# State-space convolution feeding a top-4 mixture of experts with shared expert

A Trainium2 kernel in Tile, and a series of changes to it. Each change is traced through the code, then its result is given.

The kernel builds per-head convolution kernels from complex exponentials, stores them as `kd` rows in DRAM and reads them back as shifted strips for the matmuls of `convolve`. Eight blocks of four heads are convolved, masked by length, transposed into `yT`, gated and routed, and the rows with their expert weights go to `y_rows`. The shared expert then runs over the same blocks, while the generator `slots` sorts token-expert pairs into at most 143 tiles of 128 rows, longest first within each expert. The last part is a software pipeline: `gather` fetches rows, `tokens` transposes them, `inner` and `outer`, with the transpose `turn` between them, apply weights from an eight-place ring, and an accumulating scatter adds to `out`. Tile's access tracking and slot releases order most of this; manual dependencies and marks order the ring loads and the scatters.

## The inputs

The reference program's inputs, by name, type and shape:

~~~text
x: float32 [128, 32, 512]
itok_B_78_3631: int32 [128]
L0_cond_log_dt: float32 [32]
L0_cond_C: float32 [32, 64, 2]
L0_cond_log_A_real: float32 [32, 64]
L0_cond_A_imag: float32 [32, 64]
L0_cond_D: float32 [32]
L0_ffn_gate_w: float32 [16, 512]
L0_ffn_bias: float32 [16]
L0_ffn_Wg: float32 [16, 256, 512]
L0_ffn_Wu: float32 [16, 256, 512]
L0_ffn_Wd: float32 [16, 512, 256]
L0_ffn_Sg: float32 [256, 512]
L0_ffn_Su: float32 [256, 512]
L0_ffn_Sd: float32 [512, 256]
~~~

## The kernel

This version passes the check below.

~~~python
import math
from contextlib import ExitStack
import numpy as np
import concourse.bass as bass
import concourse.tile as tile
from concourse import mybir
from concourse.masks import make_identity
from concourse._compat import with_exitstack
F32 = mybir.dt.float32
BF16 = mybir.dt.bfloat16
F16 = mybir.dt.float16
I32 = mybir.dt.int32
AF = mybir.ActivationFunctionType
ALU = mybir.AluOpType
AX = mybir.AxisListType
PSUM = bass.MemoryType.PSUM
SYNC = mybir.DependencyInfo(mybir.DependencyClass.Sync, mybir.DependencyReason.DATA)
P = 128
B, H, L, N = 128, 32, 512, 64
E, TOPK, I = 16, 4, 256
KT = L // P
IT = I // P
HB = 4
NB = H // HB
RB = 2
TB = HB * P
NC2 = H * N // P
PAD = P
YW = L + E
R = 8
SPARE = 16
ONE_HOTS = 32
AHEAD = 4
NT = (B * H * TOPK - E) // P + E
NT_MIN = B * H * TOPK // P
WSZ = 2 * KT * I + IT * L
TWO_PI = 2.0 * math.pi
C1 = 6.28125
C2 = math.floor((TWO_PI - C1) * 2.0**20) / 2.0**20
C3 = TWO_PI - C1 - C2
LN2_1 = 45426.0 / 65536.0
LN2_2 = math.log(2.0) - LN2_1
SERIES = [1.0 / math.factorial(n) for n in range(7, 0, -1)]
LA, LB = 32, 16
ROUND = 1.5 * 2.0**23
@with_exitstack
def ssm_moe_kernel(
    ctx: ExitStack,
    tc: tile.TileContext,
    x: bass.AP,
    x_t: bass.AP,
    length: bass.AP,
    log_dt: bass.AP,
    c_ri: bass.AP,
    log_a: bass.AP,
    a_imag: bass.AP,
    d_skip: bass.AP,
    gate_w: bass.AP,
    bias: bass.AP,
    w_all: bass.AP,
    out: bass.AP,
):
    nc = tc.nc
    WD = 2 * KT * I
    const = ctx.enter_context(tc.tile_pool(name="const", bufs=1))
    big = ctx.enter_context(tc.tile_pool(name="big", bufs=1))
    xp = ctx.enter_context(tc.tile_pool(name="xp", bufs=2))
    fp = ctx.enter_context(tc.tile_pool(name="fp", bufs=2))
    sp = ctx.enter_context(tc.tile_pool(name="sp", bufs=2))
    d1 = ctx.enter_context(tc.tile_pool(name="d1", bufs=1, space=bass.MemoryType.DRAM))
    ps_m = ctx.enter_context(tc.tile_pool(name="ps_m", bufs=2, space=PSUM))
    ps_g = ctx.enter_context(tc.tile_pool(name="ps_g", bufs=2, space=PSUM))
    ps_u = ctx.enter_context(tc.tile_pool(name="ps_u", bufs=2, space=PSUM))
    ps_o = ctx.enter_context(tc.tile_pool(name="ps_o", bufs=2, space=PSUM))
    conv = ctx.enter_context(ExitStack())
    ks1 = conv.enter_context(tc.tile_pool(name="ks1", bufs=1))
    yp = conv.enter_context(tc.tile_pool(name="yp", bufs=2))
    def small(name, shape, src, dtype=F32):
        t = const.tile(shape, dtype, tag=name, name=name)
        nc.sync.dma_start(out=t, in_=src)
        return t
    logs = const.tile([P, 2, NC2], F32, tag="logs", name="logs")
    for j in range(2):
        nc.sync.dma_start(
            out=logs[j * N : (j + 1) * N, 0, :], in_=log_dt[j].partition_broadcast(N)
        )
    nc.sync.dma_start(out=logs[:, 1, :], in_=log_a)
    aim = small("aim", [P, NC2], a_imag)
    cc = small("cc", [P, 2, NC2], c_ri)
    dsk = const.tile([LA, H, LB], F32, tag="dsk", name="dsk")
    nc.gpsimd.memset(dsk, 0.0)
    nc.sync.dma_start(out=dsk[LA - 1 : LA, :, LB - 1], in_=d_skip)
    len_row_i = small("len_row_i", [P, B], length.partition_broadcast(P), I32)
    len_col_i = small("len_col_i", [P, 1], length.unsqueeze(1), I32)
    bias_b = small("bias_b", [P, E], bias.partition_broadcast(P))
    gw = small("gw", [P, KT, E], gate_w)
    store = big.tile([P, 3 * WSZ + KT * H * P], F32, tag="store", name="store")
    yT = store[:, 2 * WSZ : 2 * WSZ + KT * H * P].rearrange(
        "p (n k t) -> p n k t", n=NB, k=KT
    )
    w_sh = store[:, 2 * WSZ + KT * H * P :]
    ring_flat = store[:, : R * WSZ]
    y_rows = d1.tile([B * H, YW], F32, tag="y_rows", name="y_rows")
    y_bh = y_rows.rearrange("(b h) w -> b h w", h=H)
    out_bh = out[: B * H, :].rearrange("(b h) l -> b h l", h=H)
    def load_xt(tb):
        t = xp.tile([P, KT, HB, P], F32, tag="x", name=f"xt{tb}")
        nc.sync.dma_start(out=t, in_=x_t[tb])
        return t
    def load_x(tb, name):
        t = xp.tile([P, HB, L], F32, tag="x", name=f"{name}{tb}")
        nc.sync.dma_start(out=t, in_=x[:, tb * HB : (tb + 1) * HB, :])
        return t
    ident = const.tile([P, P], F32, tag="ident", name="ident")
    make_identity(nc, ident)
    def iota(name, pattern, base, mult=0, shape=None):
        t = const.tile(shape or [P, pattern[0][1]], F32, tag=name, name=name)
        nc.gpsimd.iota(
            t,
            pattern,
            base=base,
            channel_multiplier=mult,
            allow_small_or_imprecise_dtypes=True,
        )
        return t
    lpos = iota("lpos", [[-1, L]], L - 1)
    cpos = iota("cpos", [[1, P]], 0)
    tpos = iota("tpos", [[1, NT]], 0)
    epos = iota("epos", [[1, E]], 0)
    ppos = iota("ppos", [[0, 1]], 0, 1)
    lab = const.tile([P, LA + LB], F32, tag="lab", name="lab")
    for part, n, step in ((lab[:, :LA], LA, LB), (lab[:, LA:], LB, 1)):
        nc.gpsimd.iota(
            part,
            [[-step, n]],
            base=step * (n - 1),
            channel_multiplier=0,
            allow_small_or_imprecise_dtypes=True,
        )
    half_pi = const.tile([P, 1], F32, tag="half_pi", name="half_pi")
    nc.gpsimd.memset(half_pi, math.pi / 2)
    ones = const.tile([P, P], BF16, tag="ones", name="ones")
    nc.gpsimd.memset(ones, 1.0)
    upto = const.tile([E, E], BF16, tag="upto", name="upto")
    nc.gpsimd.memset(upto, 1.0)
    nc.gpsimd.affine_select(
        out=upto,
        in_=upto,
        compare_op=ALU.is_ge,
        fill=0.0,
        base=0,
        pattern=[[1, E]],
        channel_multiplier=-1,
    )
    less = const.tile([E, P], BF16, tag="less", name="less")
    nc.gpsimd.memset(less, -float(KT - 1))
    run_on = const.tile([P, E, H], F32, tag="run_on", name="run_on")
    nc.gpsimd.memset(run_on, 1.0)
    nc.gpsimd.memset(run_on[:, :, 0:1], 0.0)
    run_e = const.tile([P, RB * HB, E], F32, tag="run_e", name="run_e")
    nc.gpsimd.memset(run_e, 1.0)
    nc.gpsimd.memset(run_e[:, :, 0:1], 0.0)
    def ptile(name):
        return const.tile([P, NC2], F32, tag=name, name=name)
    def reduce_angle(r, k):
        nc.vector.tensor_scalar(k, r, 1.0 / TWO_PI, ROUND, ALU.mult, ALU.add)
        nc.vector.tensor_scalar(k, k, ROUND, None, ALU.subtract)
        for part in (C1, C2, C3):
            nc.vector.scalar_tensor_tensor(r, k, -part, r, ALU.mult, ALU.add)
        nc.vector.tensor_scalar(r, r, -math.pi, math.pi, ALU.max, ALU.min)
    def exp_parts(v, q, k, s):
        nc.vector.tensor_scalar(v, v, -87.0, 88.0, ALU.max, ALU.min)
        nc.vector.tensor_scalar(k, v, 1.0 / math.log(2.0), ROUND, ALU.mult, ALU.add)
        nc.vector.tensor_scalar(k, k, ROUND, None, ALU.subtract)
        for part in (LN2_1, LN2_2):
            nc.vector.scalar_tensor_tensor(v, k, -part, v, ALU.mult, ALU.add)
        nc.vector.tensor_scalar(q, v, SERIES[0], None, ALU.mult)
        for c in SERIES[1:]:
            nc.vector.scalar_tensor_tensor(q, q, c, v, ALU.add, ALU.mult)
        nc.vector.tensor_scalar(s, k, 127.0, 2.0**23, ALU.add, ALU.mult)
    def exp_into(dst, v, name):
        shape = list(v.shape)
        k, q = (ks1.tile(shape, F32, tag=f"exp_{t}", name=f"{name}_{t}") for t in "kq")
        s = ks1.tile(shape, I32, tag="exp_s", name=f"{name}_s")
        exp_parts(v, q, k, s)
        nc.vector.scalar_tensor_tensor(dst, q, 1.0, s.bitcast(F32), ALU.add, ALU.mult)
    NX = LA + LB
    CHUNKS = ((0, 2), (2, 4), (6, 4), (10, 6))
    NMAX = max(n for _, n in CHUNKS)
    WMAX = NMAX * NX
    def wide(name, w, dtype=F32, most=WMAX):
        return ks1.tile([P, most], dtype, tag=name, name=f"{name}{w}")[:, :w]
    dn = const.tile([P, 2, NC2], F32, tag="dn", name="dn")
    exp_into(dn.rearrange("p a c -> p (a c)"), logs.rearrange("p a c -> p (a c)"), "dn")
    dt, nar = dn[:, 0, :], dn[:, 1, :]
    dta_r, dta_i = ptile("dta_r"), ptile("dta_i")
    nc.vector.scalar_tensor_tensor(dta_r, nar, -1.0, dt, ALU.mult, ALU.mult)
    nc.vector.tensor_mul(dta_i, aim, dt)
    f_r = ks1.tile([P, NC2, 2, LB], F32, tag="f_r", name="f_r")
    f_i = ks1.tile([P, NC2, 2, LB], F32, tag="f_i", name="f_i")
    nc.gpsimd.memset(f_r, 0.0)
    nc.gpsimd.memset(f_i, 0.0)
    zero = const.tile([2 * NMAX, PAD], F32, tag="zero", name="zero")
    nc.gpsimd.memset(zero, 0.0)
    def waves(c0, n, lead):
        w = lead + n * NX
        v, r, k, q = (wide(t, w) for t in ("wv", "wr", "wk", "wq"))
        s, mag = wide("ws", w, I32), wide("wm", w)
        def pairs(t):
            return t[:, lead:].rearrange("p (c x) -> p c x", x=NX)
        by_l = lab.unsqueeze(1).to_broadcast([P, n, NX])
        nc.vector.tensor_mul(
            pairs(r), by_l, dta_i[:, c0 : c0 + n].unsqueeze(2).to_broadcast([P, n, NX])
        )
        nc.gpsimd.tensor_mul(
            pairs(v), by_l, dta_r[:, c0 : c0 + n].unsqueeze(2).to_broadcast([P, n, NX])
        )
        if lead:
            nc.vector.tensor_copy(r[:, :lead], dta_i)
            nc.vector.tensor_copy(v[:, :lead], dta_r)
        reduce_angle(r, k)
        nc.vector.scalar_tensor_tensor(k, r, -1.0, r, ALU.mult, ALU.max)
        nc.scalar.activation(k, k, AF.Sin, bias=half_pi, scale=-1.0)
        half = None
        if lead:
            half = ptile("half")
            nc.scalar.activation(half, r[:, :lead], AF.Sin, scale=0.5)
        nc.scalar.activation(r, r, AF.Sin)
        exp_parts(v, q, wide("we", w), s)
        s = s.bitcast(F32)
        nc.vector.scalar_tensor_tensor(mag, q, 1.0, s, ALU.add, ALU.mult)
        return tuple(pairs(t) for t in (mag, k, r)), (mag, q, s, r, half)
    first, (mag, q, s, r, half) = waves(*CHUNKS[0], NC2)
    t0, t1, t2, t3 = (ptile(f"t{i}") for i in range(4))
    ex, em1, er, ei = mag[:, :NC2], ptile("em1"), ptile("er"), ptile("ei")
    nc.vector.tensor_mul(t1, q[:, :NC2], s[:, :NC2])
    nc.vector.scalar_tensor_tensor(em1, s[:, :NC2], -1.0, t1, ALU.add, ALU.add)
    nc.vector.tensor_mul(t0, half, half)
    nc.vector.scalar_tensor_tensor(t0, t0, -2.0, ex, ALU.mult, ALU.mult)
    nc.vector.tensor_add(er, t0, em1)
    nc.vector.tensor_mul(ei, ex, r[:, :NC2])
    c_r, c_i = cc[:, 0, :], cc[:, 1, :]
    nr, ni = ptile("nr"), ptile("ni")
    nc.vector.tensor_mul(t0, c_r, er)
    nc.vector.tensor_mul(t1, c_i, ei)
    nc.vector.tensor_sub(nr, t0, t1)
    nc.vector.tensor_mul(t0, c_r, ei)
    nc.vector.tensor_mul(t1, c_i, er)
    nc.vector.tensor_add(ni, t0, t1)
    rd, m0, m1 = ptile("rd"), ptile("m0"), ptile("m1")
    nc.gpsimd.tensor_mul(m0, nar, nar)
    nc.gpsimd.tensor_mul(m1, aim, aim)
    nc.gpsimd.tensor_add(m0, m0, m1)
    nc.vector.reciprocal(rd, m0)
    nc.vector.tensor_mul(t0, ni, aim)
    nc.vector.tensor_mul(t1, nr, nar)
    nc.vector.tensor_sub(t0, t0, t1)
    nc.vector.tensor_mul(t2, ni, nar)
    nc.vector.tensor_mul(t3, nr, aim)
    nc.vector.tensor_add(t2, t2, t3)
    ct_r, ct_i = ptile("ct_r"), ptile("ct_i")
    nc.vector.scalar_tensor_tensor(ct_r, t0, 2.0, rd, ALU.mult, ALU.mult)
    nc.vector.scalar_tensor_tensor(ct_i, t2, 2.0, rd, ALU.mult, ALU.mult)
    kd_of, strip = {}, {}
    def kernels(c0, n, mag, cos, sin):
        cs = slice(c0, c0 + n)
        for j in range(2):
            rows = slice(j * N, (j + 1) * N)
            nc.vector.tensor_mul(f_r[rows, cs, j, :], cos[rows, :, LA:], mag[rows, :, LA:])
            nc.gpsimd.tensor_mul(f_i[rows, cs, j, :], sin[rows, :, LA:], mag[rows, :, LA:])
        shape = [P, n, LA]
        e_r, e_i, g_r, g_i, g_t = (
            wide(t, n * LA, most=NMAX * LA).rearrange("p (c a) -> p c a", a=LA)
            for t in ("ge_r", "ge_i", "gg_r", "gg_i", "gg_t")
        )
        nc.vector.tensor_mul(e_r, cos[:, :, :LA], mag[:, :, :LA])
        nc.gpsimd.tensor_mul(e_i, sin[:, :, :LA], mag[:, :, :LA])
        by_r = ct_r[:, cs].unsqueeze(2).to_broadcast(shape)
        by_i = ct_i[:, cs].unsqueeze(2).to_broadcast(shape)
        nc.vector.tensor_mul(g_r, e_r, by_r)
        nc.gpsimd.tensor_mul(g_t, e_i, by_i)
        nc.vector.tensor_add(g_r, g_r, g_t)
        nc.vector.tensor_mul(g_i, e_r, by_i)
        nc.gpsimd.tensor_mul(e_i, e_i, by_r)
        nc.vector.tensor_sub(g_i, g_i, e_i)
        pk = ps_o.tile([P, n, 2 * LB], F32, tag="o", name=f"pk{c0}")
        for c in range(n):
            for g, f in ((g_r, f_r), (g_i, f_i)):
                nc.tensor.matmul(
                    pk[:LA, c, :],
                    lhsT=g[:, c, :],
                    rhs=f[:, c0 + c, :, :].rearrange("p j b -> p (j b)"),
                    start=(f is f_r),
                    stop=(f is f_i),
                )
        krow = ks1.tile([LA, 2 * NMAX, LB], F32, tag="krow", name=f"krow{c0}")[:, : 2 * n, :]
        nc.vector.tensor_add(
            krow,
            pk[:LA, :, :].rearrange("a c (j b) -> a (c j) b", j=2),
            dsk[:, 2 * c0 : 2 * (c0 + n), :],
        )
        kd = d1.tile([2 * n, L + PAD], F32, tag=f"kd{c0}", name=f"kd{c0}")
        nc.sync.dma_start(out=kd[:, L:], in_=zero[: 2 * n, :])
        nc.sync.dma_start(out=kd[:, :L].rearrange("h (a b) -> a h b", a=LA), in_=krow)
        for h in range(2 * c0, 2 * (c0 + n)):
            kd_of[h] = kd[h - 2 * c0 : h - 2 * c0 + 1, :]
    def kernel_strip(tb):
        s = ks1.tile([P, HB, L], F32, tag="strip", name=f"strip{tb}", bufs=2)
        each = 1 if tb == 0 else HB
        for q in range(0, HB, each):
            kd = kd_of[tb * HB + q]
            nc.sync.dma_start(
                out=s[:, q : q + each, :],
                in_=bass.AP(kd.tensor, kd.offset, [[1, P], [PAD + L, each], [1, L]]),
            )
        strip[tb] = s
    kernels(*CHUNKS[0], *first)
    kernel_strip(0)
    len_col = const.tile([P, 1], F32, tag="len_col", name="len_col")
    nc.vector.tensor_copy(len_col, len_col_i)
    key_row = const.tile([P, B], F32, tag="key_row", name="key_row")
    nc.vector.tensor_copy(key_row, len_row_i)
    key_col = const.tile([P, 1], F32, tag="key_col", name="key_col")
    for key, raw, own in ((key_row, key_row, cpos), (key_col, len_col, ppos)):
        nc.vector.tensor_scalar(key, raw, 0.0, float(L), ALU.max, ALU.min)
        nc.vector.scalar_tensor_tensor(key, key, float(P), own, ALU.mult, ALU.subtract)
    longer = const.tile([P, B], BF16, tag="longer", name="longer")
    nc.vector.tensor_scalar(longer, key_row, key_col, None, ALU.is_lt)
    reach = const.tile([P, KT], BF16, tag="reach", name="reach")
    nc.vector.memset(reach, 1.0)
    for n in range(1, KT):
        nc.vector.tensor_scalar(
            reach[:, n : n + 1], len_col, float(n * P), None, ALU.is_gt
        )
    within = const.tile([P, L], F32, tag="within", name="within")
    nc.vector.tensor_scalar(within, lpos, len_col, None, ALU.is_lt)
    def convolve(tb, q, xt, yb):
        h = tb * HB + q
        py = ps_g.tile([P, L], F32, tag="g", name=f"py{h}")
        for jt in range(KT):
            nc.tensor.matmul(
                py[:, : L - jt * P],
                lhsT=xt[:, jt, q, :],
                rhs=strip[tb][:, q, jt * P :],
                start=(jt == 0),
                stop=(jt == KT - 1),
            )
        nc.vector.tensor_mul(yb[:, q, :L], py, within)
        pt = ps_u.tile([P, KT, P], F32, tag="u", name=f"pt{h}")
        for kt in range(KT):
            nc.tensor.transpose(pt[:, kt, :], yb[:, q, kt * P : (kt + 1) * P], ident)
        nc.scalar.copy(yT[:, tb, :, q * P : (q + 1) * P], pt)
    sel = const.tile([P, E, H], F32, tag="sel", name="sel")
    choice = const.tile([P, H, E], F32, tag="choice", name="choice")
    pgs = {}
    def gates(tb):
        if tb % RB == 0:
            pgs[tb // RB] = ps_o.tile([P, 512], F32, tag="o", name=f"pg{tb}")
        pg = pgs[tb // RB]
        for q in range(HB):
            h = tb * HB + q
            n = h % (RB * HB)
            for lt in range(KT):
                nc.tensor.matmul(
                    pg[:, n * E : (n + 1) * E],
                    lhsT=yT[:, tb, lt, q * P : (q + 1) * P],
                    rhs=gw[:, lt, :],
                    start=(lt == 0),
                    stop=(lt == KT - 1),
                )
    def route(rb):
        nh = RB * HB
        hs = slice(rb * nh, (rb + 1) * nh)
        def stile(name, shape=(nh, E)):
            return sp.tile([P, *shape], F32, tag=name, name=f"{name}{rb}")
        def flat(t):
            return t.rearrange("p h e -> p (h e)")
        def over_e(t):
            return t.to_broadcast([P, nh, E])
        s, neg = stile("s"), stile("neg", (nh * E,))
        nc.vector.tensor_scalar(neg, pgs[rb][:, : nh * E], -1.0, None, ALU.mult)
        exp_into(neg, neg, f"sig{rb}")
        nc.vector.tensor_scalar(neg, neg, 1.0, None, ALU.add)
        nc.vector.reciprocal(flat(s), neg)
        nc.vector.tensor_add(s, s, bias_b.unsqueeze(1).to_broadcast([P, nh, E]))
        top = stile("top", (nh, 8))
        for n in range(nh):
            nc.vector.max(top[:, n, :], s[:, n, :])
        last = top[:, :, TOPK - 1 : TOPK]
        above, same, nth, free = stile("above"), stile("same"), stile("nth"), stile("free", (nh, 1))
        nc.vector.tensor_tensor(above, s, over_e(last), ALU.is_gt)
        nc.vector.tensor_tensor(same, s, over_e(last), ALU.is_equal)
        heads_run = run_e[:, :nh, :]
        nc.vector.tensor_tensor_scan(
            flat(nth), flat(heads_run), flat(same), 0.0, ALU.mult, ALU.add
        )
        nc.vector.tensor_reduce(free[:, :, 0], above, AX.X, ALU.add)
        nc.vector.tensor_scalar(free, free, -1.0, float(TOPK), ALU.mult, ALU.add)
        nc.vector.tensor_tensor(nth, nth, over_e(free), ALU.is_le)
        nc.vector.tensor_mul(same, same, nth)
        nc.vector.tensor_add(above, above, same)
        nc.vector.tensor_copy(sel[:, :, hs].rearrange("p e h -> p h e"), above)
        nc.vector.tensor_tensor_scan(
            flat(nth), flat(heads_run), flat(above), 0.0, ALU.mult, ALU.add
        )
        nc.vector.tensor_mul(choice[:, hs, :], nth, above)
        nc.vector.tensor_mul(s, s, above)
        tot = stile("tot", (nh, 1))
        nc.vector.tensor_reduce(tot[:, :, 0], s, AX.X, ALU.add)
        nc.vector.tensor_scalar(tot, tot, 1e-20, None, ALU.add)
        nc.vector.reciprocal(free, tot)
        cw = stile("cw")
        nc.vector.tensor_mul(cw, s, over_e(free))
        nc.sync.dma_start(out=y_bh[:, hs, L:], in_=cw)
    last = [None]
    def shared(tb):
        xb = load_x(tb, "xr")
        z = fp.tile([P, IT, TB], F32, tag="z", name=f"z{tb}")
        for it in range(IT):
            pg = ps_g.tile([P, TB], F32, tag="g", name=f"g{tb}_{it}")
            pu = ps_u.tile([P, TB], F32, tag="u", name=f"u{tb}_{it}")
            for ps, w0 in ((pg, 0), (pu, I)):
                for kt in range(KT):
                    c0 = kt * 2 * I + w0 + it * P
                    nc.tensor.matmul(
                        ps,
                        lhsT=w_sh[:, c0 : c0 + P],
                        rhs=yT[:, tb, kt, :],
                        start=(kt == 0),
                        stop=(kt == KT - 1),
                    )
            sg = fp.tile([P, TB], F32, tag="sg", name=f"sg{tb}_{it}")
            nc.scalar.activation(sg, pg, AF.Silu)
            nc.vector.tensor_mul(z[:, it, :], sg, pu)
        for q in range(HB):
            po = ps_o.tile([P, L], F32, tag="o", name=f"o{tb}_{q}")
            for it in range(IT):
                c0 = WD + it * L
                nc.tensor.matmul(
                    po,
                    lhsT=z[:, it, q * P : (q + 1) * P],
                    rhs=w_sh[:, c0 : c0 + L],
                    start=(it == 0),
                    stop=(it == IT - 1),
                )
            last[0] = nc.vector.tensor_add(xb[:, q, :], po, xb[:, q, :])
        return nc.sync.dma_start(out=out_bh[:, tb * HB : (tb + 1) * HB, :], in_=xb)
    def ctile(name, shape, dtype=F32):
        return cst.tile(shape, dtype, tag=name, name=name)
    def floor_div(out_, in_, by, n):
        nc.vector.tensor_scalar(
            out_, in_, 1.0 / by, -(by - 1) / (2.0 * by), ALU.mult, ALU.add
        )
        nc.vector.tensor_scalar(out_, out_, ROUND, None, ALU.add)
        nc.vector.tensor_scalar(out_, out_, ROUND, None, ALU.subtract)
    made = {}
    def slots():
        cnt = ctile("cnt", [P, E], BF16)
        cnt_f = ctile("cnt_f", [P, E])
        nc.vector.tensor_reduce(cnt_f, sel, AX.X, ALU.add)
        nc.vector.tensor_copy(cnt, cnt_f)
        yield
        pe = ps_m.tile([E, KT], F32, tag="m", name="pe")
        nc.tensor.matmul(pe, lhsT=cnt, rhs=reach, start=True, stop=True)
        many = ctile("many", [E, KT])
        nc.vector.tensor_copy(many, pe)
        nu, nu_b = ctile("nu", [E, 2]), ctile("nu_b", [E, 2], BF16)
        ntl, used = nu[:, 0:1], nu[:, 1:2]
        nc.vector.tensor_scalar(ntl, many[:, 0:1], float(P - 1), None, ALU.add)
        floor_div(ntl, ntl, P, 1)
        nc.vector.tensor_scalar(used, ntl, 0.0, None, ALU.is_gt)
        nc.vector.tensor_copy(nu_b, nu)
        pt = ps_m.tile([E, 2], F32, tag="m", name="pt_e")
        nc.tensor.matmul(pt, lhsT=upto, rhs=nu_b, start=True, stop=True)
        ends = ctile("ends", [E, 2])
        nc.vector.tensor_copy(ends, pt)
        tend, uend = ends[:, 0:1], ends[:, 1:2]
        tstart = ctile("tstart", [E, 1])
        nc.vector.tensor_sub(tstart, tend, ntl)
        first_slot = ctile("first_slot", [E, E], BF16)
        nc.vector.tensor_scalar(
            first_slot, ident[:E, :E], tstart, float(P), ALU.mult, ALU.mult
        )
        base = ps_m.tile([P, E], F32, tag="m", name="base")
        nc.tensor.matmul(base, lhsT=longer, rhs=cnt, start=True, stop=False)
        nc.tensor.matmul(base, lhsT=ones[:E, :], rhs=first_slot, start=False, stop=True)
        pos = ctile("pos", [P, E, H])
        nc.vector.tensor_tensor_scan(
            pos.rearrange("p e h -> p (e h)"),
            run_on.rearrange("p e h -> p (e h)"),
            sel.rearrange("p e h -> p (e h)"),
            0.0,
            ALU.mult,
            ALU.add,
        )
        nc.vector.tensor_sub(pos, pos, sel)
        nc.vector.tensor_add(pos, pos, base.unsqueeze(2).to_broadcast([P, E, H]))
        slot = ctile("slot", [P, TOPK, H])
        pick = ctile("pick", [P, H, E])
        for k in range(TOPK):
            nc.vector.scalar_tensor_tensor(
                pick, choice, float(k + 1), pos.rearrange("p e h -> p h e"), ALU.is_equal, ALU.mult
            )
            nc.vector.tensor_reduce(slot[:, k, :], pick, AX.X, ALU.add)
        stl, srow = ctile("stl", [P, TOPK, H]), ctile("srow", [P, TOPK, H])
        floor_div(stl, slot, P, TOPK * H)
        nc.vector.scalar_tensor_tensor(srow, stl, -float(P), slot, ALU.mult, ALU.add)
        t_e = tpos[:E, :]
        marks = ctile("marks", [E, KT + 1, NT], BF16)
        upto_n = ctile("upto_n", [E, KT - 1])
        nc.vector.tensor_scalar(
            upto_n, many[:, 1:], 1.0 / P, tstart, ALU.mult, ALU.add
        )
        nc.vector.tensor_scalar(marks[:, 0, :], t_e, tend, None, ALU.is_ge)
        nc.vector.tensor_scalar(marks[:, KT, :], t_e, tstart, None, ALU.is_lt)
        for n in range(1, KT):
            nc.vector.tensor_scalar(
                marks[:, n, :], t_e, upto_n[:, n - 1 : n], None, ALU.is_lt
            )
        used_b = ctile("used_b", [E, P], BF16)
        nc.vector.tensor_scalar(used_b, ones[:E, :], used, None, ALU.mult)
        pr = ps_m.tile([P, 3, NT], F32, tag="m", name="pr")
        nc.tensor.matmul(pr[:, 0, :], lhsT=ones[:E, :], rhs=marks[:, 0, :], start=True, stop=True)
        nc.tensor.matmul(pr[:, 1, :], lhsT=used_b, rhs=marks[:, 0, :], start=True, stop=True)
        for n in range(1, KT):
            nc.tensor.matmul(
                pr[:, 2, :], lhsT=ones[:E, :], rhs=marks[:, n, :], start=(n == 1), stop=False
            )
        nc.tensor.matmul(pr[:, 2, :], lhsT=less, rhs=marks[:, KT, :], start=False, stop=True)
        rows3 = ctile("rows3", [P, 3, NT])
        nc.scalar.copy(rows3, pr)
        num = rows3[:, 1, :]
        ntk = ctile("ntk", [P, NT], I32)
        nc.vector.tensor_scalar(ntk, rows3[:, 2, :], 1.0, None, ALU.add)
        texp = ctile("texp", [P, NT])
        nc.vector.tensor_scalar(texp, rows3[:, 0, :], float(E - 1), None, ALU.min)
        nc.vector.tensor_scalar(
            marks[:, 1, :], num[:E, :], float(R - 1), uend, ALU.add, ALU.is_ge
        )
        nc.vector.tensor_scalar(marks[:, 2, : R - 1], t_e[:, : R - 1], uend, None, ALU.is_ge)
        pl = ps_m.tile([P, 2, NT], F32, tag="m", name="pl")
        nc.tensor.matmul(pl[:, 0, :], lhsT=ones[:E, :], rhs=marks[:, 1, :], start=True, stop=True)
        nc.tensor.matmul(
            pl[:, 1, : R - 1], lhsT=ones[:E, :], rhs=marks[:, 2, : R - 1], start=True, stop=True
        )
        lexp, lexp0 = ctile("lexp", [1, NT], I32), ctile("lexp0", [1, R - 1], I32)
        nc.vector.tensor_scalar(lexp, pl[:1, 0, :], float(E - 1), None, ALU.min)
        nc.vector.tensor_scalar(lexp0, pl[:1, 1, : R - 1], float(E - 1), None, ALU.min)
        def trow(name, dtype=F32):
            return ctile(name, [1, NT], dtype)
        def mod_r(dst, src, add):
            nc.vector.tensor_scalar(
                dst, src, 1.0 / R, add / R - (R - 1) / (2.0 * R), ALU.mult, ALU.add
            )
            nc.vector.tensor_scalar(dst, dst, ROUND, None, ALU.add)
            nc.vector.tensor_scalar(dst, dst, ROUND, -float(R), ALU.subtract, ALU.mult)
            nc.vector.scalar_tensor_tensor(dst, src, float(add), dst, ALU.add, ALU.add)
        place, first = trow("place"), trow("first")
        woff, loff, load = trow("woff", I32), trow("loff", I32), trow("load", I32)
        mod_r(place, num[:1, :], 0)
        nc.vector.tensor_scalar(woff, place, float(WSZ), None, ALU.mult)
        mod_r(place, num[:1, :], R - 1)
        nc.vector.tensor_scalar(loff, place, float(WSZ), None, ALU.mult)
        nc.vector.memset(first, 1.0)
        nc.vector.tensor_tensor(first[:, 1:], num[:1, 1:], num[:1, : NT - 1], ALU.is_gt)
        nc.vector.scalar_tensor_tensor(
            load, pl[:1, 0, :], float(E), first, ALU.is_lt, ALU.mult
        )
        fresh = trow("fresh", I32)
        nc.vector.tensor_copy(fresh, first)
        full = trow("full", I32)
        nc.vector.tensor_scalar(full, rows3[:1, 0, :], float(E), None, ALU.is_lt)
        made.update(
            texp=texp, woff=woff, load=load, loff=loff, lexp=lexp, lexp0=lexp0, ntk=ntk, fresh=fresh, full=full
        )
        yield
        HALF = B * H // 2
        tok = ctile("tok", [P, H])
        nc.gpsimd.iota(
            tok,
            [[1, H]],
            base=-HALF,
            channel_multiplier=H,
            allow_small_or_imprecise_dtypes=True,
        )
        nc.vector.scalar_tensor_tensor(tok, tok, 0.0, tok, ALU.is_ge, ALU.add)
        cpos_h, tpos_h = ctile("cpos_h", [P, P], F16), ctile("tpos_h", [P, NT], F16)
        nc.vector.tensor_copy(cpos_h, cpos)
        nc.vector.tensor_copy(tpos_h, tpos)
        pa = ps_m.tile([P, NT], F32, tag="m", name="pa")
        n = 0
        for h in range(H):
            for k in range(TOPK):
                rows = sp.tile([P, P], F16, tag="rows", name=f"rows{h}_{k}", bufs=4)
                cols = sp.tile([P, NT], F16, tag="cols", name=f"cols{h}_{k}", bufs=4)
                nc.vector.tensor_scalar(
                    rows, cpos_h, srow[:, k, h : h + 1], None, ALU.is_equal
                )
                nc.vector.tensor_scalar(
                    cols,
                    tpos_h,
                    stl[:, k, h : h + 1],
                    tok[:, h : h + 1],
                    ALU.is_equal,
                    ALU.mult,
                )
                nc.tensor.matmul(
                    pa, lhsT=rows, rhs=cols, start=(n == 0), stop=(n == H * TOPK - 1)
                )
                n += 1
                if n % ONE_HOTS == 0 and n < H * TOPK:
                    yield
        empty, row, late = ctile("empty", [P, NT]), ctile("row", [P, NT]), ctile("late", [P, NT])
        get, put = ctile("get", [P, NT], I32), ctile("put", [P, NT], I32)
        nc.vector.tensor_scalar(empty, pa, 0.0, None, ALU.is_equal)
        nc.vector.tensor_scalar(late, pa, 0.0, None, ALU.is_gt)
        nc.vector.scalar_tensor_tensor(row, pa, float(HALF), late, ALU.add, ALU.subtract)
        nc.vector.tensor_copy(get, row)
        spare = ctile("spare", [P, SPARE, SPARE])
        nc.gpsimd.iota(
            spare,
            [[0, SPARE], [P, SPARE]],
            base=B * H - HALF,
            channel_multiplier=1,
            allow_small_or_imprecise_dtypes=True,
        )
        nc.vector.tensor_mul(empty, empty, spare.rearrange("p a b -> p (a b)")[:, :NT])
        nc.vector.tensor_add(put, empty, row)
        made.update(get=get, put=put)
        yield
    xb = load_xt(0)
    nc.sync.dma_start(out=w_sh, in_=w_all[E])
    chunk_at = {0: CHUNKS[1], 2: CHUNKS[2], HB + 1: CHUNKS[3]}
    for tb in range(NB):
        yb = yp.tile([P, HB, L], F32, tag="yb", name=f"yb{tb}")
        x_next = load_xt(tb + 1) if tb + 1 < NB else None
        for q in range(HB):
            convolve(tb, q, xb, yb)
            if tb * HB + q in chunk_at:
                c0, n = chunk_at[tb * HB + q]
                kernels(c0, n, *waves(c0, n, 0)[0])
            if q == 0 and tb + 1 < NB:
                kernel_strip(tb + 1)
        nc.scalar.dma_start(out=y_bh[:, tb * HB : (tb + 1) * HB, :L], in_=yb)
        gates(tb)
        if tb % RB == RB - 1:
            route(tb // RB)
        xb = x_next
    conv.close()
    cst = ctx.enter_context(tc.tile_pool(name="cst", bufs=1))
    gp = ctx.enter_context(tc.tile_pool(name="gp", bufs=2))
    def dep(of, on, why):
        tc.add_manual_dep(of.ins, on.ins.name, SYNC, reason=why)
    def load_expert(e, dst, cond=None):
        return nc.sync.dma_start(
            out=dst, in_=w_all[bass.ds(e, 1)].rearrange("o p w -> p (o w)"), cond=cond
        )
    def homes(pool, tag, shape, n):
        return [pool.tile(shape, F32, tag=tag, name=f"{tag}_{i}", bufs=n) for i in range(n)]
    def at(tiles, t):
        return tiles[t % len(tiles)]
    yg = homes(gp, "yg", [P, YW], AHEAD + 2)
    def gather(t):
        nc.gpsimd.indirect_dma_start(
            out=at(yg, t),
            out_offset=None,
            in_=y_rows[:, :],
            in_offset=bass.IndirectOffsetOnAxis(ap=made["get"][:, t : t + 1], axis=0),
        )
    def free_after(j):
        last = (max(j - 1, 0) * WSZ - 1) // (KT * TB)
        return min(last, NB - 1)
    adds, making = [], slots()
    loads = []
    gathered = 0
    next(making)
    for tb in range(NB):
        adds.append(shared(tb))
        next(making, None)
        while "get" in made and gathered < AHEAD:
            gather(gathered)
            gathered += 1
        while "lexp0" in made and len(loads) < R - 1 and free_after(len(loads)) <= tb:
            j = len(loads)
            e = nc.sync.value_load(made["lexp0"][0:1, j : j + 1], min_val=0, max_val=E - 1)
            loads.append(load_expert(e, ring_flat[:, j * WSZ : (j + 1) * WSZ]))
    put, texp, woff, load, loff, lexp, ntk, fresh, full = (
        made[t] for t in "put texp woff load loff lexp ntk fresh full".split()
    )
    w0s, k_ts = {}, {}
    yt = homes(gp, "yt", [P, KT, P], 2)
    wts = homes(gp, "wt", [P, 1], 4)
    junks = homes(gp, "junk", [P, E], 2)
    sgs = homes(gp, "sgt", [P, I], 2)
    zs = homes(gp, "zt", [P, I], 2)
    zts = homes(gp, "zT", [P, IT, P], 2)
    obs = homes(gp, "ob", [P, L], 3)
    p_t, p_gu = homes(ps_m, "m", [P, KT, P], 2), homes(ps_g, "g", [P, 2 * I], 2)
    p_z, p_o = homes(ps_u, "u", [P, IT, P], 2), homes(ps_o, "o", [P, L], 2)
    marks = {}
    def by_tiles(k_t, some):
        with tc.If(k_t > 2) as many:
            with tc.If(k_t > 3) as all4:
                some(4)
            with all4.Else():
                some(3)
        with many.Else():
            with tc.If(k_t > 1) as two:
                some(2)
            with two.Else():
                some(1)
    def tokens(t):
        pt = at(p_t, t)
        def transposes(n):
            for q in range(KT - n, KT):
                nc.tensor.transpose(pt[:, q, :], at(yg, t)[:, q * P : (q + 1) * P], ident)
        if t < len(p_t):
            transposes(KT)
        else:
            by_tiles(k_ts[t], transposes)
        nc.scalar.copy(at(yt, t), pt)
        weight = nc.vector.scalar_tensor_tensor(
            at(junks, t),
            epos,
            texp[:, t : t + 1],
            at(yg, t)[:, L:],
            ALU.is_equal,
            ALU.mult,
            accum_out=at(wts, t),
        )
        if t == 0:
            dep(weight, last[0], "VectorE is not to wait for a gather within the shared expert")
    def in_ring(t, mm):
        for other in loads[t + 1 :]:
            tc.declare_no_dep(mm.ins, other.ins, reason="another place of the ring")
        dep(mm, loads[t], "the tile's expert")
    def registers(t):
        w0s[t] = nc.tensor.value_load(
            woff[0:1, t : t + 1], min_val=0, max_val=(R - 1) * WSZ
        )
        k_ts[t] = nc.tensor.value_load(ntk[0:1, t : t + 1], min_val=1, max_val=KT)
    def inner(t):
        pgu = at(p_gu, t)
        def products(n):
            for q in range(KT - n, KT):
                mm = nc.tensor.matmul(
                    pgu,
                    lhsT=at(yt, t)[:, q, :],
                    rhs=ring_flat[:, bass.ds(w0s[t] + q * 2 * I, 2 * I)],
                    start=(q == KT - n),
                    stop=(q == KT - 1),
                )
                in_ring(t, mm)
        by_tiles(k_ts[t], products)
        sg = at(sgs, t)
        nc.scalar.activation(sg, pgu[:, :I], AF.Silu)
        nc.vector.scalar_tensor_tensor(
            at(zs, t), pgu[:, I:], at(wts, t), sg, ALU.mult, ALU.mult
        )
    def turn(t):
        for it in range(IT):
            nc.tensor.transpose(
                at(p_z, t)[:, it, :], at(zs, t)[:, it * P : (it + 1) * P], ident
            )
        nc.vector.tensor_copy(at(zts, t), at(p_z, t))
    def outer(t):
        po = at(p_o, t)
        for it in range(IT):
            mm = nc.tensor.matmul(
                po,
                lhsT=at(zts, t)[:, it, :],
                rhs=ring_flat[:, bass.ds(w0s[t] + WD + it * L, L)],
                start=(it == 0),
                stop=(it == IT - 1),
            )
            in_ring(t, mm)
        ob = at(obs, t)
        nc.vector.tensor_copy(ob, po)
        add = nc.gpsimd.indirect_dma_start(
            out=out,
            out_offset=bass.IndirectOffsetOnAxis(ap=put[:, t : t + 1], axis=0),
            in_=ob,
            in_offset=None,
            compute_op=ALU.add,
        )
        dep(add, marks[t], "the rows it adds to")
        for other in adds:
            tc.declare_no_dep(add.ins, other.ins, reason="other rows, or behind the mark")
        adds.append(add)
    def order(t):
        new = nc.sync.value_load(fresh[0:1, t : t + 1], min_val=0, max_val=1)
        with tc.If(new > 0):
            wait = nc.sync.nop()
            for other in adds:
                dep(wait, other, "the rows they add to")
        marks[t] = nc.sync.nop()
    with tc.manual_schedule(engines=None):
        registers(0)
        def turn_of(step):
            if step + AHEAD < NT:
                gather(step + AHEAD)
            else:
                nc.gpsimd.nop()
            if step >= 2:
                order(step - 2)
                turn(step - 2)
            if step < NT:
                tokens(step)
            if 1 <= step <= NT:
                inner(step - 1)
            if step >= 2:
                outer(step - 2)
            if step + 1 < NT:
                registers(step + 1)
            if 1 <= step < NT:
                t = step - 1
                e = nc.sync.value_load(lexp[0:1, t : t + 1], min_val=0, max_val=E - 1)
                to = nc.sync.value_load(loff[0:1, t : t + 1], min_val=0, max_val=(R - 1) * WSZ)
                go = nc.sync.value_load(load[0:1, t : t + 1], min_val=0, max_val=1)
                ld = load_expert(e, ring_flat[:, bass.ds(to, WSZ)], go)
                for other in loads:
                    tc.declare_no_dep(ld.ins, other.ins, reason="another place of the ring")
                loads.append(ld)
        for step in range(NT_MIN + 2):
            turn_of(step)
        def rest(step):
            if step == NT + 2:
                return
            _, (some,) = nc.values_load_multi_w_load_instructions(
                full[0:1, step - 2 : step - 1], min_val=0, max_val=1
            )
            with tc.If(some > 0):
                turn_of(step)
                rest(step + 1)
        rest(NT_MIN + 2)
def _laid_out(inputs):
    a = {k: np.asarray(v) for k, v in inputs.items()}
    wg, wu, wd = (
        np.concatenate([a[f"L0_ffn_W{k}"], a[f"L0_ffn_S{k}"][None]], axis=0) for k in "gud"
    )
    rows = E + 1
    wg, wu = (
        w[..., ::-1].reshape(rows, I, KT, P).transpose(0, 3, 2, 1) for w in (wg, wu)
    )
    wgu = np.concatenate([wg, wu], axis=3).reshape(rows, P, KT * 2 * I)
    wd = wd.reshape(rows, L, IT, P).transpose(0, 3, 2, 1).reshape(rows, P, IT * L)
    laid = {
        "x": a["x"],
        "x_t": a["x"].reshape(B, NB, HB, KT, P).transpose(1, 4, 3, 2, 0),
        "length": a["itok_B_78_3631"],
        "log_dt": a["L0_cond_log_dt"].reshape(NC2, 2).T,
        "c_ri": a["L0_cond_C"].reshape(NC2, P, 2).transpose(1, 2, 0),
        "log_a": a["L0_cond_log_A_real"].reshape(NC2, P).T,
        "a_imag": a["L0_cond_A_imag"].reshape(NC2, P).T,
        "d_skip": a["L0_cond_D"].reshape(1, H),
        "gate_w": a["L0_ffn_gate_w"][:, ::-1].reshape(E, KT, P).transpose(2, 1, 0),
        "bias": a["L0_ffn_bias"],
        "w_all": np.concatenate([wgu, wd], axis=2),
    }
    return {k: np.ascontiguousarray(v) for k, v in laid.items()}
def kernel(**inputs):
    import concourse.bacc as bacc
    from concourse.bass_utils import run_bass_kernel_spmd
    nc = bacc.Bacc("TRN2", target_bir_lowering=False, num_devices=1)
    arrays, args = {}, []
    for name, a in _laid_out(inputs).items():
        arrays[f"in_{name}"] = a
        args.append(
            nc.dram_tensor(
                f"in_{name}", a.shape, mybir.dt.from_np(a.dtype), kind="ExternalInput"
            ).ap()
        )
    args.append(nc.dram_tensor("out_0", (B * H + SPARE * P, L), F32, kind="ExternalOutput").ap())
    with tile.TileContext(nc) as tc:
        ssm_moe_kernel(tc, *args)
    r = run_bass_kernel_spmd(nc, [arrays], core_ids=[0])
    return np.asarray(r.results[0]["out_0"])[: B * H].reshape(B, H, L)
~~~

## The check

Each version is built for the chip and then run in the instruction-level simulator with its race detector on. The run must end, and the outputs must be finite and agree with the reference within bounds. A version can fail by a data race (a PSUM bank conflict among them), a semaphore race, a deadlock, NaN or inf, wrong values, a read of memory that it has not written, or a refusal by the build. The simulator fills memory that was never written with NaN and refuses most reads of bytes that still belong to an earlier tile. Tile gives a tile its slot at its first write; tiles of one tag take their slots in the order in which the code first writes them, while other ready work may be reordered; a deadlock over slots is found when the kernel is built.

## Change 1, to the kernel above

~~~diff
--- before.py
+++ after.py
@@ -412,7 +412,6 @@
         cw = stile("cw")
         nc.vector.tensor_mul(cw, s, over_e(free))
         nc.sync.dma_start(out=y_bh[:, hs, L:], in_=cw)
-    last = [None]
     def shared(tb):
         xb = load_x(tb, "xr")
         z = fp.tile([P, IT, TB], F32, tag="z", name=f"z{tb}")
@@ -443,7 +442,7 @@
                     start=(it == 0),
                     stop=(it == IT - 1),
                 )
-            last[0] = nc.vector.tensor_add(xb[:, q, :], po, xb[:, q, :])
+            nc.vector.tensor_add(xb[:, q, :], po, xb[:, q, :])
         return nc.sync.dma_start(out=out_bh[:, tb * HB : (tb + 1) * HB, :], in_=xb)
     def ctile(name, shape, dtype=F32):
         return cst.tile(shape, dtype, tag=name, name=name)
@@ -719,7 +718,7 @@
         else:
             by_tiles(k_ts[t], transposes)
         nc.scalar.copy(at(yt, t), pt)
-        weight = nc.vector.scalar_tensor_tensor(
+        nc.vector.scalar_tensor_tensor(
             at(junks, t),
             epos,
             texp[:, t : t + 1],
@@ -728,8 +727,6 @@
             ALU.mult,
             accum_out=at(wts, t),
         )
-        if t == 0:
-            dep(weight, last[0], "VectorE is not to wait for a gather within the shared expert")
     def in_ring(t, mm):
         for other in loads[t + 1 :]:
             tc.declare_no_dep(mm.ins, other.ins, reason="another place of the ring")
~~~

The change removes the `last` list and the manual dependency that held the first expert-weight operation in `tokens(0)` behind the final `tensor_add` of `shared`. Two things are to be checked: whether that operation still follows the writes of `yg` and `texp` that it reads, and whether VectorE can wait for the first gather at any permitted position without a cycle of waits.

`texp` is written by `nc.vector.tensor_scalar(texp, rows3[:, 0, :], float(E - 1), None, ALU.min)`, in the section of `slots` that runs at `tb` 0. `get` is made by the sixth `next`, at `tb` 4, and there `gather(0)` to `gather(3)` fill four of the six `yg` homes. The weight operation reads `texp[:, t : t + 1]` and `at(yg, t)[:, L:]` as tiles, so Tile records both as read-after-write and emits the waits. The removed `dep` named only a `tensor_add` on `xb` and carried neither order.

`gather(0)` needs `get`, eight stores of `yb` and four of `cw`. Their VectorE producers are ancestors of the weight operation, so every permitted position lies behind them. The schedule is one list in which each instruction follows what it depends on; an instruction queued ahead of those producers waits only for earlier entries. `junk_0` and `wt_0` are the first tiles of their tags, so no earlier tile of the tag holds their slots. A stalled VectorE is therefore released by the gather.

Verdict: it passes the check.

Result: the version passed the check.

## Change 2, on top of change 1

~~~diff
--- before.py
+++ after.py
@@ -160,6 +160,24 @@
     run_e = const.tile([P, RB * HB, E], F32, tag="run_e", name="run_e")
     nc.gpsimd.memset(run_e, 1.0)
     nc.gpsimd.memset(run_e[:, :, 0:1], 0.0)
+    len_col = const.tile([P, 1], F32, tag="len_col", name="len_col")
+    nc.vector.tensor_copy(len_col, len_col_i)
+    key_row = const.tile([P, B], F32, tag="key_row", name="key_row")
+    nc.vector.tensor_copy(key_row, len_row_i)
+    key_col = const.tile([P, 1], F32, tag="key_col", name="key_col")
+    for key, raw, own in ((key_row, key_row, cpos), (key_col, len_col, ppos)):
+        nc.vector.tensor_scalar(key, raw, 0.0, float(L), ALU.max, ALU.min)
+        nc.vector.scalar_tensor_tensor(key, key, float(P), own, ALU.mult, ALU.subtract)
+    longer = const.tile([P, B], BF16, tag="longer", name="longer")
+    nc.vector.tensor_scalar(longer, key_row, key_col, None, ALU.is_lt)
+    reach = const.tile([P, KT], BF16, tag="reach", name="reach")
+    nc.vector.memset(reach, 1.0)
+    for n in range(1, KT):
+        nc.vector.tensor_scalar(
+            reach[:, n : n + 1], len_col, float(n * P), None, ALU.is_gt
+        )
+    within = const.tile([P, L], F32, tag="within", name="within")
+    nc.vector.tensor_scalar(within, lpos, len_col, None, ALU.is_lt)
     def ptile(name):
         return const.tile([P, NC2], F32, tag=name, name=name)
     def reduce_angle(r, k):
@@ -627,20 +645,22 @@
         nc.vector.tensor_add(put, empty, row)
         made.update(get=get, put=put)
         yield
+    kernels(*CHUNKS[0], *first)
+    kernel_strip(0)
     xb = load_xt(0)
     nc.sync.dma_start(out=w_sh, in_=w_all[E])
-    chunk_at = {0: CHUNKS[1], 2: CHUNKS[2], HB + 1: CHUNKS[3]}
+    later = list(CHUNKS[1:])
     for tb in range(NB):
         yb = yp.tile([P, HB, L], F32, tag="yb", name=f"yb{tb}")
         x_next = load_xt(tb + 1) if tb + 1 < NB else None
         for q in range(HB):
             convolve(tb, q, xb, yb)
-            if tb * HB + q in chunk_at:
-                c0, n = chunk_at[tb * HB + q]
-                kernels(c0, n, *waves(c0, n, 0)[0])
-            if q == 0 and tb + 1 < NB:
-                kernel_strip(tb + 1)
-        nc.scalar.dma_start(out=y_bh[:, tb * HB : (tb + 1) * HB, :L], in_=yb)
+        nc.sync.dma_start(out=y_bh[:, tb * HB : (tb + 1) * HB, :L], in_=yb)
+        if later:
+            c0, n = later.pop(0)
+            kernels(c0, n, *waves(c0, n, 0)[0])
+        if tb + 1 < NB:
+            kernel_strip(tb + 1)
         gates(tb)
         if tb % RB == RB - 1:
             route(tb // RB)
@@ -697,26 +717,10 @@
     p_t, p_gu = homes(ps_m, "m", [P, KT, P], 2), homes(ps_g, "g", [P, 2 * I], 2)
     p_z, p_o = homes(ps_u, "u", [P, IT, P], 2), homes(ps_o, "o", [P, L], 2)
     marks = {}
-    def by_tiles(k_t, some):
-        with tc.If(k_t > 2) as many:
-            with tc.If(k_t > 3) as all4:
-                some(4)
-            with all4.Else():
-                some(3)
-        with many.Else():
-            with tc.If(k_t > 1) as two:
-                some(2)
-            with two.Else():
-                some(1)
     def tokens(t):
         pt = at(p_t, t)
-        def transposes(n):
-            for q in range(KT - n, KT):
-                nc.tensor.transpose(pt[:, q, :], at(yg, t)[:, q * P : (q + 1) * P], ident)
-        if t < len(p_t):
-            transposes(KT)
-        else:
-            by_tiles(k_ts[t], transposes)
+        for kt in range(KT):
+            nc.tensor.transpose(pt[:, kt, :], at(yg, t)[:, kt * P : (kt + 1) * P], ident)
         nc.scalar.copy(at(yt, t), pt)
         nc.vector.scalar_tensor_tensor(
             at(junks, t),
@@ -738,6 +742,7 @@
         k_ts[t] = nc.tensor.value_load(ntk[0:1, t : t + 1], min_val=1, max_val=KT)
     def inner(t):
         pgu = at(p_gu, t)
+        k_t = k_ts[t]
         def products(n):
             for q in range(KT - n, KT):
                 mm = nc.tensor.matmul(
@@ -748,7 +753,16 @@
                     stop=(q == KT - 1),
                 )
                 in_ring(t, mm)
-        by_tiles(k_ts[t], products)
+        with tc.If(k_t > 2) as many:
+            with tc.If(k_t > 3) as all4:
+                products(4)
+            with all4.Else():
+                products(3)
+        with many.Else():
+            with tc.If(k_t > 1) as two:
+                products(2)
+            with two.Else():
+                products(1)
         sg = at(sgs, t)
         nc.scalar.activation(sg, pgu[:, :I], AF.Silu)
         nc.vector.scalar_tensor_tensor(
@@ -792,7 +806,6 @@
                 dep(wait, other, "the rows they add to")
         marks[t] = nc.sync.nop()
     with tc.manual_schedule(engines=None):
-        registers(0)
         def turn_of(step):
             if step + AHEAD < NT:
                 gather(step + AHEAD)
@@ -807,8 +820,8 @@
                 inner(step - 1)
             if step >= 2:
                 outer(step - 2)
-            if step + 1 < NT:
-                registers(step + 1)
+            if step < NT:
+                registers(step)
             if 1 <= step < NT:
                 t = step - 1
                 e = nc.sync.value_load(lexp[0:1, t : t + 1], min_val=0, max_val=E - 1)
~~~

The change adds a second copy of the length-mask block, a second `kernels(*CHUNKS[0], *first)` and `kernel_strip(0)`, moves later chunks to block ends, transposes all `KT` pieces in `tokens`, and calls `registers(step)`. Two things are to be checked: whether each repeated `const` tile gets its single slot after its predecessor's last use, and whether `w0s` and `k_ts` are loaded before every use.

The added block writes `len_col`, `key_row`, `key_col`, `longer`, `reach` and `within` into `const`, with `bufs=1`, all on VectorE. `within` and `reach` read `len_col`; `longer` reads both keys. The later block rebinds the names before `convolve` or `slots` uses them, so its first writes stand behind every access of the first six, and each release waits only on earlier instructions. The first `kd0` has two stores and four strip loads, all traced before the second `kd[:, L:]` store. `first` is intact as well: `waves` next takes `wm`, `wk` and `wr` inside the loop. Blocks 0, 1 and 2 each pop one chunk before `kernel_strip(tb + 1)`, so `kd_of` holds the heads that each strip reads.

In `turn_of(s)`, `registers(s)` follows `outer(s - 2)`. `inner(s - 1)` and `outer(s - 2)` use loads of steps s-1 and s-2, while `tokens` loops over `range(KT)` and takes no count. Steps 0 to 129 are unconditional, and `rest` nests each later step inside the `tc.If` of the one before. The last load, at step 142, serves `inner(142)` at 143 and `outer(142)` at 144.

Verdict: it passes the check.

Result: the version passed the check.

## Change 3, on top of change 2

~~~diff
--- before.py
+++ after.py
@@ -430,6 +430,7 @@
         cw = stile("cw")
         nc.vector.tensor_mul(cw, s, over_e(free))
         nc.sync.dma_start(out=y_bh[:, hs, L:], in_=cw)
+    last = [None]
     def shared(tb):
         xb = load_x(tb, "xr")
         z = fp.tile([P, IT, TB], F32, tag="z", name=f"z{tb}")
@@ -460,7 +461,7 @@
                     start=(it == 0),
                     stop=(it == IT - 1),
                 )
-            nc.vector.tensor_add(xb[:, q, :], po, xb[:, q, :])
+            last[0] = nc.vector.tensor_add(xb[:, q, :], po, xb[:, q, :])
         return nc.sync.dma_start(out=out_bh[:, tb * HB : (tb + 1) * HB, :], in_=xb)
     def ctile(name, shape, dtype=F32):
         return cst.tile(shape, dtype, tag=name, name=name)
@@ -806,6 +807,7 @@
                 dep(wait, other, "the rows they add to")
         marks[t] = nc.sync.nop()
     with tc.manual_schedule(engines=None):
+        registers(0)
         def turn_of(step):
             if step + AHEAD < NT:
                 gather(step + AHEAD)
@@ -820,8 +822,8 @@
                 inner(step - 1)
             if step >= 2:
                 outer(step - 2)
-            if step < NT:
-                registers(step)
+            if step + 1 < NT:
+                registers(step + 1)
             if 1 <= step < NT:
                 t = step - 1
                 e = nc.sync.value_load(lexp[0:1, t : t + 1], min_val=0, max_val=E - 1)
~~~

The change records the latest `tensor_add` of `shared` in `last` and loads each tile's `w0s` and `k_ts` one step earlier, starting with `registers(0)`. Two things are to be checked: whether every register value survives until `outer(t)` has used it, and whether `registers(step + 1)` has run on every path through `rest` where `inner` or `outer` needs its values.

`registers(t)` makes two `nc.tensor.value_load` calls and keeps each result under its own index, `w0s[t]` and `k_ts[t]`. The load now stands behind `outer` in step t-1, and for tile 0 before the first step. `inner(t)` in step t+1 is the last use of `k_ts[t]`; `outer(t)` in step t+2 is the last use of `w0s[t]`. In step s, `registers(s + 1)` follows `outer(s - 2)`, so the live values are `w0s` for s-1, s and s+1 and `k_ts` for s and s+1. Those five are separate values, each held to its last use. The `last` list only keeps a Python reference to an instruction that was emitted already.

Steps 0 to 129 run unconditionally and load tiles 0 to 130. `rest(130)` enters `turn_of(130)` inside a `tc.If`, where `inner(129)` and `outer(128)` have their values, and `rest(131)` is nested inside that same branch. A step is thus reached only through its predecessor. Step 141 loads tile 142; `inner(142)` runs in step 143 and `outer(142)` in step 144.

Verdict: it passes the check.

Result: the version passed the check.

## Change 4, on top of change 1

~~~diff
--- before.py
+++ after.py
@@ -627,20 +627,22 @@
         nc.vector.tensor_add(put, empty, row)
         made.update(get=get, put=put)
         yield
+    kernels(*CHUNKS[0], *first)
+    kernel_strip(0)
     xb = load_xt(0)
     nc.sync.dma_start(out=w_sh, in_=w_all[E])
-    chunk_at = {0: CHUNKS[1], 2: CHUNKS[2], HB + 1: CHUNKS[3]}
+    later = list(CHUNKS[1:])
     for tb in range(NB):
         yb = yp.tile([P, HB, L], F32, tag="yb", name=f"yb{tb}")
         x_next = load_xt(tb + 1) if tb + 1 < NB else None
         for q in range(HB):
             convolve(tb, q, xb, yb)
-            if tb * HB + q in chunk_at:
-                c0, n = chunk_at[tb * HB + q]
-                kernels(c0, n, *waves(c0, n, 0)[0])
-            if q == 0 and tb + 1 < NB:
-                kernel_strip(tb + 1)
-        nc.scalar.dma_start(out=y_bh[:, tb * HB : (tb + 1) * HB, :L], in_=yb)
+        nc.sync.dma_start(out=y_bh[:, tb * HB : (tb + 1) * HB, :L], in_=yb)
+        if later:
+            c0, n = later.pop(0)
+            kernels(c0, n, *waves(c0, n, 0)[0])
+        if tb + 1 < NB:
+            kernel_strip(tb + 1)
         gates(tb)
         if tb % RB == RB - 1:
             route(tb // RB)
~~~

The change adds a second `kernels(*CHUNKS[0], *first)` and `kernel_strip(0)` before the convolution loop, runs later chunks and strips after each block's convolutions, and stores `yb` from the sync queue. Two things are to be checked: whether the second `kd0` can disturb the first strip's reads, and whether `kd_of` holds every head that `kernel_strip(tb + 1)` reads.

The first `kernels(*CHUNKS[0], *first)` makes two stores into the first `kd0`, and `kernel_strip(0)` reads it with four loads, because `each` is 1 for `tb == 0`. All six use `nc.sync`, where, by the Trainium skill's page "DMA: Bandwidth & Descriptors", the queue alone does not order completions. Tile's access tracking does, for the stores and loads of the first `kd0`; the second `kd0` is a tile of its own from `d1`. All six are traced before the second `kd0` is written. The inputs in `first` still own `wm`, `wk` and `wr`, which `waves` retakes only in the loop.

`CHUNKS` covers heads 0–3, 4–11, 12–19 and 20–31. Blocks 0, 1 and 2 each pop one chunk before `kernel_strip(tb + 1)`. Strip 1 reads heads 4–7 from block 0's pop, strip 3 starts at 12 from block 1's, and strip 5 starts at 20 from block 2's. Each group of four lies within one `kd`. With `bufs=2`, strip 1 takes the slot of the first strip, and strip 2 that of block 0, already convolved.

Verdict: it passes the check.

Result: the version passed the check.

## Change 5, on top of change 1

~~~diff
--- before.py
+++ after.py
@@ -713,10 +713,7 @@
         def transposes(n):
             for q in range(KT - n, KT):
                 nc.tensor.transpose(pt[:, q, :], at(yg, t)[:, q * P : (q + 1) * P], ident)
-        if t < len(p_t):
-            transposes(KT)
-        else:
-            by_tiles(k_ts[t], transposes)
+        by_tiles(k_ts[t], transposes)
         nc.scalar.copy(at(yt, t), pt)
         nc.vector.scalar_tensor_tensor(
             at(junks, t),
~~~

The change makes `tokens` choose its number of transposes by `by_tiles(k_ts[t], transposes)` for every tile, dropping the full `KT` transposes of the first two. Two things are to be checked: whether `k_ts[t]` is loaded before `tokens(t)` branches on it, and whether every part of `pt` that `nc.scalar.copy(at(yt, t), pt)` reads has been written in that tile.

`registers(0)` stands before the steps, and `turn_of(step)` calls `registers(step + 1)` after `outer`, so `k_ts[t]` is loaded one step before `tokens(t)` branches on it. The first place holds.

`transposes(n)` writes `pt[:, q, :]` only for `q` from `KT - n`, while `nc.scalar.copy(at(yt, t), pt)` reads all four pieces, 2048 bytes per partition. `ntk` is 1 plus the number of `n` in 1 to 3 with `t` below `many[:, n] / P + tstart`. An expert's first tile gets 4 from a single pair longer than 384; its second tile needs 129 such pairs. Tile 1, as a second tile with fewer, takes `some(3)` or less and leaves piece 0, bytes 0 to 511, unwritten.

Tag `m` has two slots, taken in turn by `pe`, `pt_e`, `base`, `pr`, `pl`, `pa`, `m_0` and `m_1`. So `m_1` lies on `pa`, whose 143 fp32 columns fill bytes 0 to 571, and the copy reads bytes that still belong to `pa`. A chip would not be harmed, since `products(n)` skips the same pieces of `yt`; the simulator refuses the read.

Verdict: it reads memory that it has not written, or goes out of bounds.

Result: the version read memory that it had not written, or went out of bounds.

~~~text
RuntimeError: Attempt to read data for psum tensor m_1_2518 (id: 144) accessed memory that's potentially conflicting with
  - pa_1508 (line 589, id: 94)
~~~
